# A change to a kernel

A Trainium2 kernel in raw Bass. Each change is traced through the code before it is run; then its result is given, and at the end why.

## The inputs

From the reference program:

~~~python
kernel_name = 'mk_adaln_ffn_d1_seqx_r2_4aee00'
~~~

The reference program's inputs, by name, type and shape:

~~~text
x: float32 [4, 1024, 1024]
fside_BxSxS_0: float32 [4, 1024, 1024]
cond_512: float32 [4, 256]
L0_cond_w: float32 [1024]
L0_cond_u: float32 [1024]
L0_ffn_w_r: float32 [1024]
L0_ffn_b_r: float32 []
L0_ffn_w1: float32 [1024, 4096]
L0_ffn_b1: float32 [4096]
L0_ffn_w2: float32 [4096, 1024]
L0_ffn_b2: float32 [1024]
~~~

## The kernel

This version passes the check below. Parts that the changes do not touch are left out, as marked.

~~~python
# ... lines 1 to 5 stand in the diff
FP32R = mybir.dt.float32r
FP16 = mybir.dt.float16
INT32 = mybir.dt.int32
UINT32 = mybir.dt.uint32
ALU = mybir.AluOpType
ACT = mybir.ActivationFunctionType
AXIS_X = mybir.AxisListType.X
P = 128
E30 = float(np.exp(np.float32(30.0)))
DEN_FLOOR = 1e-8
PERIOD = 6
FIRST = 1
def timetable(n_tiles, n_blocks):
# ... lines 19 to 29 stand in the diff
        slots[base + 5] += [("divide_b", i), ("keep", i)]
    end = FIRST + PERIOD * n_tiles
    slots[end] += [("score_part", n_tiles - 1), ("score", 0)]
    slots[end + 1] += [("score_rows", 0), ("rank_a", 0)]
    slots[end + 2] += [("rank_b", 0)]
    slots[end + 3] += [("one_hot", 0)]
    slots[end + 4] += [("choose", 0), ("fetch", 0)]
    for j in range(n_blocks):
# ... lines 38 to 54 stand in the diff
    return steps
def wkv_ffn(nc, x, kv, cond, w, u, w_r, b_r, w1, b1, w2, b2, y_rows, out):
    B, T, C = x.shape
    F = w1.shape[1]
    K = T // 2
    NT, NC, NB = T // P, C // P, K // P
    LOT = 1024
    LT = LOT // P
    UNITS = 2 * LT * (F // LOT)
    assert (NT, NC, NB, LT, UNITS) == (8, 8, 4, 8, 64)
    TILES = B * NC
    RING = 4
    LEAD = RING - 1
    STEPS = timetable(NC, NB)
# ... lines 69 to 71 left out
    UNIT_CREDIT, HID_CREDIT, ACC_CREDIT, OUT_CREDIT = 1, 2, 2, 1
    with ExitStack() as ctx:
        def sb(name, shape, dtype=FP32):
            return ctx.enter_context(nc.sbuf_tensor(name, shape, dtype))
        def ps(name, shape):
            return ctx.enter_context(nc.psum_tensor(name, shape, FP32))
        def sem(name):
            return ctx.enter_context(nc.semaphore(name))
        w_raw = sb("w_raw", [P, 2, LT, 2 * P])
        w_hi = [sb(f"w_hi{k}", [P, LT, P], FP32R) for k in range(RING)]
        w_lo = [sb(f"w_lo{k}", [P, LT, P], FP32R) for k in range(RING)]
        x_hi = sb("x_hi", [P, NC, K], FP32R)
        x_lo = sb("x_lo", [P, NC, K], FP32R)
        h_hi = sb("h_hi", [P, LT, K], FP32R)
        h_lo = sb("h_lo", [P, LT, K], FP32R)
# ... lines 87 to 104 stand in the diff
        tok_i = gate[:, K:K + NT].bitcast(INT32)
        slot_id = sb("slot_id", [P, K], FP16)
        tok_id = sb("tok_id", [P, NT], FP16)
# ... lines 108 to 114 stand in the diff
        dec_w = sb("dec_w", [P, NC])
        tf = sb("tf", [P, B])
        dec_f = sb("dec_f", [P, B])
        inv_c = sb("inv_c", [P, B])
        dec = sb("dec", [P, NC])
        inv_c_now = sb("inv_c_now", [P, 1])
        parts = sb("parts", [P, NT, NC])
        score = sb("score", [P, 2, NT])
        counts = sb("counts", [P, NT, 3])
        rank = sb("rank", [P, NT])
        row_base = sb("row_base", [P, 1])
        idx_y = sb("idx_y", [P, NB], UINT32)
        idx_next = sb("idx_next", [P, NB], UINT32)
        idx_now = sb("idx_now", [P, NB], UINT32)
        bank = [ps(f"bank{k}", [P, K]) for k in range(2)]
        kT = ps("kT", [P, T])
        denT = ps("denT", [P, T])
        numT = ps("numT", [P, T])
        chosen = numT[:, 0:NB]
# ... lines 134 to 137 left out
        const_dve = sem("const_dve")
        raw_loaded = [sem(f"raw_loaded{k}") for k in range(2)]
        hi_split = sem("hi_split")
        lo_split = sem("lo_split")
        unit_done = sem("unit_done")
# ... lines 143 to 153 stand in the diff
        ek_done = sem("ek_done")
        ekv_done = sem("ekv_done")
        gate_done = sem("gate_done")
        decay_set = sem("decay_set")
        den_step = sem("den_step")
        den_done = sem("den_done")
        num_step = sem("num_step")
        num_done = sem("num_done")
        denT_done = sem("denT_done")
# ... lines 163 to 169 stand in the diff
        score_rows_done = sem("score_rows_done")
        count_step = sem("count_step")
        hot_step = sem("hot_step")
# ... lines 173 to 175 left out
        row_fetched = [sem(f"row_fetched{j}") for j in range(NB)]
# ... lines 177 to 179 left out
        x_row_loaded = [sem(f"x_row_loaded{j}") for j in range(NB)]
        outT_done = sem("outT_done")
        out_done = sem("out_done")
        scattered = sem("scattered")
        pool_passed = sem("pool_passed")
        def wait(eng, semaphore, count):
            if not (isinstance(count, int) and count <= 0):
# ... lines 187 to 192 stand in the diff
        def _(sp):
            for k, vec in enumerate((w, u, b2)):
                sp.dma_start(vec_rows[k * NC:(k + 1) * NC, :], vec.rearrange("(t p) -> t p", p=P)).then_inc(const_loaded, 16)
            sp.dma_start(vec_rows[3 * NC:NV, :], b1.rearrange("(t p) -> t p", p=P)).then_inc(const_loaded, 16)
            sp.dma_start(cond_all, cond.partition_broadcast(P)).then_inc(const_loaded, 16)
            sp.dma_start(wr_row[:], w_r.partition_broadcast(P)).then_inc(const_loaded, 16)
            sp.dma_start(br_col[:], b_r.partition_broadcast(P)).then_inc(const_loaded, 16)
            def met():
                sp.wait_ge(const_loaded, 16 * 7)
            def load_weights(b, pair):
                lot, r = divmod(2 * pair, 2 * LT)
                if r < LT:
                    src = w1[:, lot * LOT + r * P:lot * LOT + (r + 2) * P]
                else:
                    src = w2[lot * LOT:(lot + 1) * LOT, (r - LT) * P:(r - LT + 2) * P]
                wait(sp, lo_split, UNITS * b + 2 * pair - 2)
                sp.dma_start(w_raw[:, pair % 2], src.rearrange("(k p) n -> p k n", p=P)).then_inc(raw_loaded[pair % 2], 16)
            def front_step(step, i, fb):
                n = NC * fb + i
                cs = slice(i * P, (i + 1) * P)
# ... lines 213 to 226 stand in the diff
                        for j in range(NB):
# ... lines 228 to 234 stand in the diff
            def kv_b(fb):
                return of_batch(kv.rearrange("b t c -> (b t) c"), fb)
            def x_b(fb):
# ... lines 238 to 248 stand in the diff
                        if pair < UNITS // 2:
                            load_weights(b, pair)
                        else:
                            load_weights(b + 1, pair - UNITS // 2)
                    if front:
                        for step, i in STEPS[s]:
                            front_step(step, i, b + 1)
            with sp.Fori(0, B - 1) as b:
# ... lines 257 to 264 stand in the diff
            pe.sem_inc(outT_done, OUT_CREDIT)
            pe.wait_ge(const_loaded, 16 * 7)
            pe.wait_ge(const_pool, 2)
            nc.tensor.transpose(kT[:, 0:NV], vec_rows, ident[0:NV, 0:NV]).then_inc(const_pe, 1)
            def turn(dst, src, count, ready):
# ... lines 270 to 291 stand in the diff
                elif step == "choose":
                    pe.wait_ge(hot_step, 9 * fb + 9)
                    for j in range(NB):
                        for t in range(NT):
                            last = nc.tensor.matmul(chosen[:, j:j + 1], one_hot[:, t, j * P:(j + 1) * P],
                                                    tok_id[:, t:t + 1], start=(t == 0), stop=(t == NT - 1))
                    last.then_inc(chosen_done, 1)
                elif step == "take_rows":
                    pe.wait_ge(row_fetched[i], 16 * (fb + 1))
                    if i == 0:
                        pe.wait_ge(exp_done, 3 * NC * (fb + 1))
                    elif i == 1:
                        pe.wait_ge(idx_step, 3 * fb + 2)
                    else:
                        pe.wait_ge(x_split, NB * fb + i - 1)
                    turn(kT if i % 2 == 0 else numT, lambda k: quad[:, i, k * P:(k + 1) * P], NC, rowT_done)
            for step, i in PROLOGUE:
                front_step(step, i, 0)
            def unit(b, s):
                lot, r = divmod(s, 2 * LT)
                hidden = LT * (F // LOT) * b + LT * lot
                k_hi, k_lo = w_hi[s % RING], w_lo[s % RING]
                if r < 2:
                    pe.wait_ge(acc_done, ACC_CREDIT + hidden - 1 + r)
                elif r < LT + 2:
                    pe.wait_ge(gelu_done, hidden + r - 1)
                else:
                    pe.wait_ge(acc_done, ACC_CREDIT + hidden + r - LT - 1)
                if s == 0:
                    pe.wait_ge(x_split, NB * (b + 1))
                pe.wait_ge(lo_split, UNITS * b + s + 1)
                m_hi, m_lo = (x_hi, x_lo) if r < LT else (h_hi, h_lo)
                for k in range(LT):
# ... lines 325 to 328 left out
                    last = nc.tensor.matmul(bank[s % 2][:], k_lo[:, k, :], m_hi[:, k, :], start=False, stop=(k == LT - 1))
                last.then_inc(unit_done, 1)
            def output_back(b, front):
                pe.wait_ge(acc_done, ACC_CREDIT + LT * (F // LOT) * (b + 1))
                if front:
                    pe.wait_ge(x_split, NB * (b + 2))
                for j in range(NB):
                    if j == 3:
                        pe.wait_ge(out_done, OUT_CREDIT + NB * b + 1)
# ... lines 338 to 349 left out
        def _(act):
            act.wait_ge(const_dve, 1)
            nc.scalar.activation(dec_w[:], w_col, ACT.Exp).then_inc(const_act, 1)
            act.wait_ge(const_act, 1)
            nc.scalar.activation(dec_w[:], dec_w[:], ACT.Exp, scale=-1.0).then_inc(const_act, 1)
            act.wait_ge(const_dve, 2)
            nc.scalar.activation(tf[:], tf[:], ACT.Exp, scale=-1.0).then_inc(const_act, 1)
            def split_hi(b, s):
                pair = s // 2
                wait(act, unit_done, UNIT_CREDIT + UNITS * b + s - LEAD)
                act.wait_ge(raw_loaded[pair % 2], 16 * (UNITS // 4 * b + pair // 2 + 1))
                nc.scalar.activation(w_hi[s % RING][:], w_raw[:, pair % 2, :, (s % 2) * P:(s % 2 + 1) * P],
# ... lines 362 to 382 stand in the diff
                    src = kT if i % 2 == 0 else numT
                    nc.scalar.activation(x_hi[:, :, i * P:(i + 1) * P], src[:].rearrange("p (c r) -> p c r", r=P),
# ... lines 385 to 393 stand in the diff
                    if s + LEAD < UNITS:
                        split_hi(b, s + LEAD)
                    elif front:
                        split_hi(b + 1, s + LEAD - UNITS)
                    if r < LT:
                        m = LT * (F // LOT) * b + LT * lot + r
                        act.wait_ge(unit_done, UNIT_CREDIT + UNITS * b + s + 1)
                        act.wait_ge(hid_done, HID_CREDIT + m - 1)
                        nc.scalar.activation(h_raw[:, r % 2, :], bank[s % 2][:], ACT.Gelu_apprx_tanh,
                                             bias=b1_col[:, LT * lot + r:LT * lot + r + 1]).then_inc(gelu_done, 1)
                    if front:
                        for step, i in STEPS[s]:
                            front_step(step, i, b + 1)
# ... lines 407 to 410 left out
        def _(dve):
            dve.sem_inc(hid_done, HID_CREDIT)
            dve.sem_inc(acc_done, ACC_CREDIT)
            dve.sem_inc(out_done, OUT_CREDIT)
            dve.wait_ge(const_pe, 1)
            nc.vector.tensor_copy(cols[:], kT[:, 0:NV]).then_inc(const_dve, 1)
            nc.vector.tensor_reduce(tf[:], cond_all, AXIS_X, ALU.add).then_inc(const_dve, 1)
            dve.wait_ge(const_act, 3)
            nc.vector.tensor_scalar(tf[:], tf[:], 1.0, None, ALU.add).then_inc(const_dve, 1)
            dve.wait_ge(const_dve, 3)
            nc.vector.reciprocal(tf[:], tf[:]).then_inc(const_dve, 1)
            dve.wait_ge(const_dve, 4)
            nc.vector.tensor_scalar(dec_f[:], tf[:], 0.5, 0.5, ALU.mult, ALU.add).then_inc(const_dve, 1)
# ... lines 424 to 437 stand in the diff
                done = RANK_OPS * fb + (3 * tiles[0] - 1 if tiles[0] else 0)
                for t in tiles:
# ... lines 440 to 457 stand in the diff
                        nc.vector.tensor_scalar(inv_c_now[:], inv_c[:, bass.ds(fb, 1)], 1.0, None,
                                                ALU.mult).then_inc(decay_set, 1)
# ... lines 460 to 506 stand in the diff
                    nc.vector.tensor_reduce(score[:, 0, :], parts[:], AXIS_X, ALU.add).then_inc(score_step, 1)
                    dve.wait_ge(score_step, 3 * fb + 1)
                    nc.vector.tensor_scalar(score[:, 1, :], score[:, 0, :], br_col[:, 0:1], None,
                                            ALU.add).then_inc(score_step, 1)
                    dve.wait_ge(score_step, 3 * fb + 2)
                    dve.wait_ge(numT_done, NC * (fb + 1))
                    nc.vector.tensor_copy(nf[:].rearrange("p (t c) -> p t c", c=P),
                                          score[:, 1, :].unsqueeze(2).to_broadcast([P, NT, P])).then_inc(score_step, 1)
                elif step == "rank_a":
                    dve.wait_ge(score_rows_done, fb + 1)
                    rank_tiles(fb, range(0, NT // 2))
                elif step == "rank_b":
                    rank_tiles(fb, range(NT // 2, NT))
                elif step == "one_hot":
# ... lines 521 to 527 stand in the diff
                elif step == "choose":
                    dve.wait_ge(chosen_done, fb + 1)
                    wait(dve, idx_copied, fb)
                    nc.vector.tensor_copy(idx_y[:], chosen).then_inc(idx_step, 1)
                    nc.vector.tensor_scalar(idx_next[:], chosen, row_base[:, 0:1], None, ALU.add).then_inc(idx_step, 1)
                    dve.wait_ge(idx_step, 3 * fb + 2)
                    nc.vector.tensor_scalar(row_base[:], row_base[:], float(T), None, ALU.add).then_inc(idx_step, 1)
                elif step == "take_rows":
                    dve.wait_ge(x_hi_done, NB * fb + i + 1)
                    src = kT if i % 2 == 0 else numT
                    rows = slice(i * P, (i + 1) * P)
                    nc.vector.tensor_tensor(x_lo[:, :, rows], src[:].rearrange("p (c r) -> p c r", r=P),
# ... lines 540 to 545 stand in the diff
                    if r < LT:
                        m = LT * (F // LOT) * b + LT * lot + r
                        dve.wait_ge(gelu_done, m + 1)
                        nc.vector.tensor_copy(h_hi[:, r, :], h_raw[:, r % 2, :]).then_inc(hid_hi_done, 1)
                        dve.wait_ge(hid_hi_done, m + 1)
                        nc.vector.tensor_tensor(h_lo[:, r, :], h_raw[:, r % 2, :], h_hi[:, r, :].bitcast(FP32),
# ... lines 552 to 561 stand in the diff
                for j in range(NB):
                    dve.wait_ge(outT_done, OUT_CREDIT + NB * b + j + 1)
                    dve.wait_ge(x_row_loaded[j], 16 * (b + 1))
                    nc.vector.tensor_tensor(x_row[:, j, :], (denT, kT, numT, denT)[j][:], x_row[:, j, :],
                                            ALU.add).then_inc(out_done, 1)
            with dve.Fori(0, B - 1) as b:
                batch(b, True)
            batch(B - 1, False)
        @block.gpsimd
        def _(pool):
            nc.gpsimd.memset(ident[:], 0.0).then_inc(const_pool, 1)
            pool.wait_ge(const_pool, 1)
            nc.gpsimd.affine_select(out=ident[:], in_=ident[:], compare_op=ALU.not_equal, fill=1.0, base=0,
                                    pattern=[[-1, P]], channel_multiplier=1).then_inc(const_pool, 1)
            nc.gpsimd.memset(before[:], 1.0).then_inc(const_pool, 1)
            nc.gpsimd.iota(iota_i, pattern=[[1, K]], base=0, channel_multiplier=0).then_inc(const_pool, 1)
            nc.gpsimd.iota(tok_i, pattern=[[P, NT]], base=0, channel_multiplier=1).then_inc(const_pool, 1)
            pool.wait_ge(const_pool, 3)
            nc.gpsimd.affine_select(out=before[:], in_=before[:], compare_op=ALU.is_gt, fill=0.0, base=0,
                                    pattern=[[-1, P]], channel_multiplier=1).then_inc(const_pool, 1)
            def passed():
                pool.sem_inc(pool_passed, 1)
            def split_lo(b, s):
                pair = s // 2
                pool.wait_ge(hi_split, UNITS * b + s + 1)
                nc.gpsimd.tensor_tensor(w_lo[s % RING][:], w_raw[:, pair % 2, :, (s % 2) * P:(s % 2 + 1) * P],
# ... lines 588 to 614 stand in the diff
                            out=quad[:, j, :], out_offset=None, in_=y_rows,
                            in_offset=bass.IndirectOffsetOnAxis(ap=idx_y[:, j:j + 1], axis=0),
                        ).then_inc(row_fetched[j], 16)
            def fetch_x_rows(fb):
                wait(pool, scattered, 16 * NB * fb)
                pool.wait_ge(idx_step, 3 * fb + 2)
                passed()
                nc.gpsimd.tensor_copy(idx_now[:], idx_next[:]).then_inc(idx_copied, 1)
                pool.wait_ge(idx_copied, fb + 1)
                passed()
                for j in range(NB):
                    nc.gpsimd.indirect_dma_start(
                        out=x_row[:, j, :], out_offset=None, in_=x_rows,
                        in_offset=bass.IndirectOffsetOnAxis(ap=idx_now[:, j:j + 1], axis=0),
                    ).then_inc(x_row_loaded[j], 16)
# ... lines 630 to 665 stand in the diff
_INS = ["x", "fside_BxSxS_0", "cond_512", "L0_cond_w", "L0_cond_u", "L0_ffn_w_r", "L0_ffn_b_r",
        "L0_ffn_w1", "L0_ffn_b1", "L0_ffn_w2", "L0_ffn_b2"]
def kernel(**inputs):
    import numpy as _np
    import concourse.bacc as _bacc
    from concourse import mybir as _mybir
    from concourse.bass_utils import run_bass_kernel_spmd as _run
    nc = _bacc.Bacc("TRN2", target_bir_lowering=False, num_devices=1, dynamic_dma_scratch_size=4096)
    arrays, args = {}, []
    for name in _INS:
# ... lines 676 to 679 left out
        args.append(nc.dram_tensor(f"in_{name}", a.shape, _mybir.dt.from_np(a.dtype), kind="ExternalInput").ap())
    B, T, C = arrays["in_x"].shape
# ... lines 682 to 686 left out
~~~

## The check

Each version is built for the chip and then run in the instruction-level simulator with its race detector on. The run must end, and the outputs must be finite and agree with the reference within bounds. A version can fail by a data race, a semaphore race, a deadlock, NaN or inf, wrong values, a read of memory that it has not written, or a refusal by the build. The simulator fills memory that was never written with NaN and refuses most reads of bytes that still belong to an earlier tile. The race detector takes semaphore waits and drains, with what follows from them, as order. Queue order serves between TensorE's matmuls and transposes, except in the row-tile case below; on another engine it does not order a compute instruction's write after an earlier compute instruction's read, whatever the distance. It also counts as data races, when nothing orders them, two engines on one PSUM bank and 32-partition quadrant, reads included; two matmuls from different row tiles of one tiling mode into one bank and quadrant; and two Pool instructions in which different Q7 cores both read or both write the same 16 partitions, the cores being counted from each operand's start partition. A wait on an engine's compute instruction covers its earlier compute instructions. Most reads of SBUF or PSUM bytes last written under another tensor's name are refused, padding included.

## Change 1, to the kernel above

~~~diff
--- before.py
+++ after.py
@@ -1,5 +1,6 @@
 import numpy as np
 from contextlib import ExitStack
+from types import SimpleNamespace
 import concourse.bass as bass
 from concourse import mybir
 FP32 = mybir.dt.float32
@@ -19,11 +20,12 @@
     slots = [[] for _ in range(64)]
     for i in range(n_tiles):
         base = FIRST + PERIOD * i
-        slots[base - 3 if i else 0].append(("load", i))
+        if i:
+            slots[base - 3].append(("load", i))
         slots[base] += [("keys", i), ("weigh", i)]
         if i:
             slots[base].append(("score_part", i - 1))
-        slots[base + 1].append(("den_scans", i))
+        slots[base + 1] += [("clamp", i), ("den_scans", i)]
         slots[base + 2].append(("num_scans", i))
         slots[base + 3] += [("num_sum", i), ("den_back", i)]
         slots[base + 4] += [("num_back", i), ("divide_a", i)]
@@ -38,17 +40,19 @@
         slots[56 + j].append(("take_rows", j))
     return slots
 def prologue_steps(n_tiles, n_blocks):
-    steps = [("load", 0), ("keys", 0)]
+    steps = [("load", 0), ("load", 1), ("keys", 0), ("weigh", 0), ("clamp", 0)]
     for i in range(n_tiles):
         if i + 1 < n_tiles:
-            steps.append(("load", i + 1))
-        steps.append(("weigh", i))
+            steps += [("keys", i + 1), ("weigh", i + 1)]
+        if i + 2 < n_tiles:
+            steps.append(("load", i + 2))
+        steps += [("den_scans", i), ("den_back", i)]
         if i + 1 < n_tiles:
-            steps.append(("keys", i + 1))
-        steps.append(("den_scans", i))
+            steps.append(("clamp", i + 1))
+        steps += [(s, i) for s in ("num_scans", "num_back", "divide_a", "divide_b")]
         if i:
             steps.append(("score_part", i - 1))
-        steps += [(s, i) for s in ("den_back", "num_scans", "num_sum", "num_back", "divide_a", "divide_b", "keep")]
+        steps.append(("keep", i))
     steps.append(("score_part", n_tiles - 1))
     steps += [(s, 0) for s in ("score", "score_rows", "rank_a", "rank_b", "one_hot", "choose", "fetch")]
     steps += [("take_rows", j) for j in range(n_blocks)]
@@ -87,18 +91,25 @@
         h_raw = sb("h_raw", [P, 2, K])
         acc = sb("acc", [P, NC, K])
         x_row = sb("x_row", [P, NB, C])
-        kv_in = sb("kv_in", [P, NT, P])
-        x_in = sb("x_in", [P, NT, P])
+        def front_buffers(kv_in, x_in, gate, quad, sums, ry):
+            ek, v, euk, ekv = (quad[:, k, :] for k in range(4))
+            df, db, nf, nb = (sums[:, k, :] for k in range(4))
+            return SimpleNamespace(kv_in=kv_in, x_in=x_in, gate=gate, ek=ek, v=v, euk=euk, ekv=ekv,
+                                   df=df, db=db, nf=nf, nb=nb, rec=ry[0], y=ry[1])
+        tiles_in = sb("tiles_in", [P, 2, NT, P])
         gate = sb("gate", [P, T])
         quad = sb("quad", [P, 4, T])
-        ek, v, euk, ekv = (quad[:, k, :] for k in range(4))
-        df = sb("df", [P, T])
-        db = sb("db", [P, T])
-        nf = sb("nf", [P, T])
-        nb = sb("nb", [P, T])
+        sums = sb("sums", [P, 4, T])
         ry = sb("ry", [P, 2, T])
-        rec, y = ry[:, 0, :], ry[:, 1, :]
         one_hot = ry[:, :, :].rearrange("p a t -> p (a t)").bitcast(FP16).rearrange("p (t k) -> p t k", k=K)
+        even = front_buffers(tiles_in[:, 0], tiles_in[:, 1], gate[:, :], quad, sums, (ry[:, 0, :], ry[:, 1, :]))
+        spare = w_raw[:, :, :, :].rearrange("p a (h t) k -> p (a h) (t k)", h=2)
+        odd = front_buffers(spare[:, 0].rearrange("p (t c) -> p t c", c=P), spare[:, 1].rearrange("p (t c) -> p t c", c=P),
+                            spare[:, 2], acc[:, :, :].rearrange("p (a t) k -> p a (t k)", a=4), x_row,
+                            (spare[:, 3], h_raw[:, :, :].rearrange("p a k -> p (a k)")))
+        def buffers(fb, i):
+            return odd if isinstance(fb, int) and i % 2 else even
+        nf, db = even.nf, even.db
         ident = sb("ident", [P, P])
         before = sb("before", [P, P])
         iota_i = gate[:, 0:K].bitcast(INT32)
@@ -108,7 +119,7 @@
         wr_row = sb("wr_row", [P, C])
         br_col = sb("br_col", [P, 1])
         NV = 3 * NC + F // P
-        cond_all = nf[:, :].rearrange("p (b c) -> p b c", b=B)
+        cond_all = nf.rearrange("p (b c) -> p b c", b=B)
         vec_rows = db[0:NV, 0:P]
         cols = sb("cols", [P, NV])
         w_col, u_col, b2_col, b1_col = cols[:, 0:NC], cols[:, NC:2 * NC], cols[:, 2 * NC:3 * NC], cols[:, 3 * NC:]
@@ -143,11 +154,10 @@
         gelu_done = sem("gelu_done")
         hid_hi_done = sem("hid_hi_done")
         hid_done = sem("hid_done")
-        acc_init = sem("acc_init")
         acc_done = sem("acc_done")
-        kv_loaded = sem("kv_loaded")
-        x_loaded = sem("x_loaded")
-        x_copied = sem("x_copied")
+        kv_loaded = [sem(f"kv_loaded{k}") for k in range(2)]
+        x_loaded = [sem(f"x_loaded{k}") for k in range(2)]
+        x_copied = [sem(f"x_copied{k}") for k in range(2)]
         keys_done = sem("keys_done")
         exp_done = sem("exp_done")
         gate_exp = sem("gate_exp")
@@ -163,7 +173,7 @@
         numT_done = sem("numT_done")
         rec_step = sem("rec_step")
         y_done = sem("y_done")
-        y_stored = sem("y_stored")
+        y_stored = [sem(f"y_stored{k}") for k in range(2)]
         yw_done = sem("yw_done")
         part_done = sem("part_done")
         score_step = sem("score_step")
@@ -187,6 +197,12 @@
                 eng.wait_ge(semaphore, count)
         def known(eng, count):
             return count if isinstance(count, int) else eng.snap(count)
+        def tiles_free(fb, n):
+            return n - 1 if isinstance(fb, int) else n
+        def last_here(fb, i):
+            if isinstance(fb, int):
+                return i % 2, i // 2
+            return (i - 1) % 2, NC // 2 * fb + (i + 1) // 2
         RANK_OPS = 3 * NT - 1
         block = ctx.enter_context(nc.Block())
         @block.sync
@@ -213,14 +229,17 @@
                 if step == "load":
                     kv_src = kv_b(fb)[:, :, cs]
                     x_src = x_b(fb)[:, :, cs]
-                    n, n_copied = known(sp, n), known(sp, 16 * n)
+                    f = buffers(fb, i)
+                    free = tiles_free(fb, n)
+                    parity, n_copied = last_here(fb, i)
+                    n, n_copied = known(sp, free), known(sp, 16 * n_copied)
                     met()
                     wait(sp, keys_done, n)
-                    sp.dma_start(kv_in[:], kv_src).then_inc(kv_loaded, 16)
+                    sp.dma_start(f.kv_in, kv_src).then_inc(kv_loaded[i % 2], 16)
                     met()
                     wait(sp, gate_exp, n)
-                    wait(sp, x_copied, n_copied)
-                    sp.dma_start(x_in[:], x_src).then_inc(x_loaded, 16)
+                    wait(sp, x_copied[parity], n_copied)
+                    sp.dma_start(f.x_in, x_src).then_inc(x_loaded[i % 2], 16)
                 elif step == "keep":
                     y_dst = y_rows.rearrange("(t p) c -> p t c", p=P)[:, :, cs]
                     if i == 0:
@@ -228,7 +247,7 @@
                             wait(sp, row_fetched[j], 16 * fb)
                     met()
                     sp.wait_ge(y_done, n + 1)
-                    sp.dma_start(y_dst, y.rearrange("p (t c) -> p t c", c=P)).then_inc(y_stored, 16)
+                    sp.dma_start(y_dst, buffers(fb, i).y.rearrange("p (t c) -> p t c", c=P)).then_inc(y_stored[i % 2], 16)
             def of_batch(rows, fb):
                 start = fb * T if isinstance(fb, int) else sp.snap(fb * T)
                 return rows[bass.ds(start, T), :].rearrange("(t p) c -> p t c", p=P)
@@ -238,11 +257,17 @@
                 return of_batch(x_rows, fb)
             for k, (step, i) in enumerate(PROLOGUE):
                 front_step(step, i, 0)
-                if (step, i) == ("load", 1):
+                if (step, i) == ("keep", NC - 1):
+                    sp.wait_ge(keys_done, NC)
+                    sp.wait_ge(gate_exp, NC)
+                    sp.wait_ge(x_copied[1], 16 * (NC // 2))
                     load_weights(0, 0)
+                    sp.wait_ge(part_done, NC)
                     load_weights(0, 1)
             load_weights(0, 2)
             def batch(b, front):
+                if front:
+                    front_step("load", 0, b + 1)
                 for s in range(UNITS):
                     if s % 2 == 0 and (front or s // 2 + 3 < UNITS // 2):
                         pair = s // 2 + 3
@@ -257,8 +282,9 @@
                 batch(b, True)
             batch(B - 1, False)
             sp.wait_ge(scattered, 16 * NB * B)
-            sp.wait_ge(x_copied, 16 * TILES)
-            sp.wait_ge(y_stored, 16 * TILES)
+            for k in range(2):
+                sp.wait_ge(x_copied[k], 16 * (TILES // 2))
+                sp.wait_ge(y_stored[k], 16 * (TILES // 2))
         @block.tensor
         def _(pe):
             pe.sem_inc(unit_done, UNIT_CREDIT)
@@ -270,22 +296,35 @@
                 for k in range(count):
                     last = nc.tensor.transpose(dst[:, k * P:(k + 1) * P], src(k), ident[:])
                 last.then_inc(ready, 1)
+            def turn_sum(dst, sources, ready):
+                for k in range(NT):
+                    for a, src in enumerate(sources):
+                        last = nc.tensor.matmul(dst[:, k * P:(k + 1) * P], src[:, k * P:(k + 1) * P], ident[:],
+                                                start=(a == 0), stop=(a == len(sources) - 1))
+                last.then_inc(ready, 1)
             def front_step(step, i, fb):
                 n = NC * fb + i
+                f = buffers(fb, i)
                 if step == "keys":
-                    pe.wait_ge(kv_loaded, 16 * (n + 1))
+                    pe.wait_ge(kv_loaded[i % 2], 16 * (NC // 2 * fb + i // 2 + 1))
                     wait(pe, exp_done, 3 * n)
                     if i == 0 and not isinstance(fb, int):
                         pe.wait_ge(out_done, OUT_CREDIT + NB * (fb - 1))
                     if isinstance(n, int) and n == 0:
                         pe.wait_ge(const_dve, 1)
-                    turn(kT, lambda k: kv_in[:, k, :], NT, keys_done)
+                    turn(kT, lambda k: f.kv_in[:, k, :], NT, keys_done)
+                elif step == "den_back" and isinstance(fb, int):
+                    pe.wait_ge(den_step, 3 * n + 3)
+                    turn_sum(denT, (f.df, f.db), denT_done)
+                elif step == "num_back" and isinstance(fb, int):
+                    pe.wait_ge(num_step, 4 * n + 4)
+                    turn_sum(numT, (f.nf, f.nb, f.euk), numT_done)
                 elif step == "den_back":
                     pe.wait_ge(den_done, n + 1)
-                    turn(denT, lambda k: df[:, k * P:(k + 1) * P], NT, denT_done)
+                    turn(denT, lambda k: f.df[:, k * P:(k + 1) * P], NT, denT_done)
                 elif step == "num_back":
                     pe.wait_ge(num_done, n + 1)
-                    turn(numT, lambda k: nf[:, k * P:(k + 1) * P], NT, numT_done)
+                    turn(numT, lambda k: f.nf[:, k * P:(k + 1) * P], NT, numT_done)
                 elif step == "score_rows":
                     pe.wait_ge(score_step, 3 * fb + 3)
                     turn(denT, lambda k: nf[:, k * P:(k + 1) * P], NT, score_rows_done)
@@ -362,21 +401,25 @@
                                      ACT.Copy).then_inc(hi_split, 1)
             def front_step(step, i, fb):
                 n = NC * fb + i
+                f = buffers(fb, i)
                 if step == "weigh":
                     act.wait_ge(keys_done, n + 1)
-                    wait(act, num_done, n)
+                    if isinstance(fb, int):
+                        wait(act, numT_done, n - 1)
+                    else:
+                        act.wait_ge(num_done, n)
                     if i == 0:
                         wait(act, rowT_done, NB * fb)
-                    nc.scalar.activation(ek, kT[:], ACT.Exp).then_inc(exp_done, 1)
-                    nc.scalar.activation(v, kT[:], ACT.Copy).then_inc(exp_done, 1)
-                    nc.scalar.activation(euk, kT[:], ACT.Exp, bias=u_col[:, i:i + 1]).then_inc(exp_done, 1)
+                    nc.scalar.activation(f.ek, kT[:], ACT.Exp).then_inc(exp_done, 1)
+                    nc.scalar.activation(f.v, kT[:], ACT.Copy).then_inc(exp_done, 1)
+                    nc.scalar.activation(f.euk, kT[:], ACT.Exp, bias=u_col[:, i:i + 1]).then_inc(exp_done, 1)
                     x_dst = out_rows[bass.ds(fb * T, T), i * P:(i + 1) * P].rearrange("(t p) c -> p t c", p=P)
-                    act.wait_ge(x_loaded, 16 * (n + 1))
-                    act.dma_start(x_dst, x_in[:]).then_inc(x_copied, 16)
-                    wait(act, y_done, n)
+                    act.wait_ge(x_loaded[i % 2], 16 * (NC // 2 * fb + i // 2 + 1))
+                    act.dma_start(x_dst, f.x_in).then_inc(x_copied[i % 2], 16)
+                    wait(act, y_done, tiles_free(fb, n))
                     if isinstance(n, int) and n == 0:
-                        act.wait_ge(const_dve, 13)
-                    nc.scalar.activation(gate[:], x_in[:].rearrange("p t c -> p (t c)"), ACT.Exp,
+                        act.wait_ge(const_dve, 15)
+                    nc.scalar.activation(f.gate, f.x_in.rearrange("p t c -> p (t c)"), ACT.Exp,
                                          scale=-1.0).then_inc(gate_exp, 1)
                 elif step == "take_rows":
                     act.wait_ge(rowT_done, NB * fb + i + 1)
@@ -385,9 +428,11 @@
                                          ACT.Copy).then_inc(x_hi_done, 1)
             for step, i in PROLOGUE:
                 front_step(step, i, 0)
-                if (step, i) == ("weigh", 2):
-                    for s in range(LEAD):
-                        split_hi(0, s)
+                if step == "score":
+                    split_hi(0, 0)
+                    split_hi(0, 1)
+                elif step == "one_hot":
+                    split_hi(0, 2)
             def batch(b, front):
                 for s in range(UNITS):
                     lot, r = divmod(s, 2 * LT)
@@ -424,14 +469,15 @@
             nc.vector.tensor_scalar(inv_c[:], tf[:], 0.2, 0.8, ALU.mult, ALU.add).then_inc(const_dve, 1)
             dve.wait_ge(const_dve, 6)
             nc.vector.reciprocal(inv_c[:], inv_c[:]).then_inc(const_dve, 1)
-            nc.vector.memset(db[:, T - 1:T], 0.0).then_inc(const_dve, 1)
-            nc.vector.memset(nb[:, T - 1:T], 0.0).then_inc(const_dve, 1)
+            for f in (even, odd):
+                nc.vector.memset(f.db[:, T - 1:T], 0.0).then_inc(const_dve, 1)
+                nc.vector.memset(f.nb[:, T - 1:T], 0.0).then_inc(const_dve, 1)
             nc.vector.memset(counts[:], 0.0).then_inc(const_dve, 1)
             nc.vector.memset(row_base[:], 0.0).then_inc(const_dve, 1)
             dve.wait_ge(const_pool, 5)
             nc.vector.tensor_copy(slot_id[:], iota_i).then_inc(const_dve, 1)
             nc.vector.tensor_copy(tok_id[:], tok_i).then_inc(const_dve, 1)
-            dve.wait_ge(const_dve, 13)
+            dve.wait_ge(const_dve, 15)
             def count(out, in0, scalar, op, t):
                 nc.vector.tensor_scalar(out, in0, scalar, 0.0, op, ALU.add, accum_out=t).then_inc(count_step, 1)
             def rank_tiles(fb, tiles):
@@ -440,18 +486,23 @@
                     col = score[:, 1, t:t + 1]
                     if t:
                         wait(dve, count_step, done)
-                        count(df[:, 0:t * P], denT[:, 0:t * P], col, ALU.is_ge, counts[:, t, 0:1])
+                        count(even.df[:, 0:t * P], denT[:, 0:t * P], col, ALU.is_ge, counts[:, t, 0:1])
                         done = done + 1
                     wait(dve, count_step, done)
-                    count(df[:, t * P:T], denT[:, t * P:T], col, ALU.is_gt, counts[:, t, 1:2])
+                    count(even.df[:, t * P:T], denT[:, t * P:T], col, ALU.is_gt, counts[:, t, 1:2])
                     done = done + 1
                     dve.wait_ge(count_step, done)
-                    nc.vector.scalar_tensor_tensor(df[:, t * P:(t + 1) * P], denT[:, t * P:(t + 1) * P], col, before[:],
+                    nc.vector.scalar_tensor_tensor(even.df[:, t * P:(t + 1) * P], denT[:, t * P:(t + 1) * P], col, before[:],
                                                    ALU.is_equal, ALU.mult, accum_out=counts[:, t, 2:3]).then_inc(count_step, 1)
                     done = done + 1
             def front_step(step, i, fb):
                 n = NC * fb + i
-                if step == "den_scans":
+                f = buffers(fb, i)
+                free = tiles_free(fb, n)
+                if step == "clamp":
+                    dve.wait_ge(exp_done, 3 * n + 1)
+                    nc.vector.tensor_scalar(f.ek, f.ek, E30, None, ALU.min).then_inc(ek_done, 1)
+                elif step == "den_scans":
                     if i == 0:
                         nc.vector.tensor_scalar(dec[:], dec_w[:], dec_f[:, bass.ds(fb, 1)], None,
                                                 ALU.mult).then_inc(decay_set, 1)
@@ -460,47 +511,50 @@
                     decay = dec[:, i:i + 1].to_broadcast([P, T])
                     dve.wait_ge(decay_set, 2 * fb + 2)
                     dve.wait_ge(ek_done, n + 1)
-                    wait(dve, denT_done, n)
-                    nc.vector.tensor_tensor_scan(df[:], decay, ek, 0.0, ALU.mult, ALU.add).then_inc(den_step, 1)
-                    nc.vector.tensor_tensor_scan(db[:, T - 2::-1], ek[:, T - 1:0:-1], decay[:, 0:T - 1], 0.0,
+                    wait(dve, denT_done, free)
+                    nc.vector.tensor_tensor_scan(f.df, decay, f.ek, 0.0, ALU.mult, ALU.add).then_inc(den_step, 1)
+                    nc.vector.tensor_tensor_scan(f.db[:, T - 2::-1], f.ek[:, T - 1:0:-1], decay[:, 0:T - 1], 0.0,
                                                  ALU.add, ALU.mult).then_inc(den_step, 1)
                     dve.wait_ge(den_step, 3 * n + 1)
                     dve.wait_ge(exp_done, 3 * n + 3)
-                    nc.vector.scalar_tensor_tensor(df[:], euk, E30, df[:], ALU.min, ALU.add).then_inc(den_step, 1)
-                    dve.wait_ge(den_step, 3 * n + 3)
-                    nc.vector.tensor_tensor(df[:], df[:], db[:], ALU.add).then_inc(den_done, 1)
+                    nc.vector.scalar_tensor_tensor(f.df, f.euk, E30, f.df, ALU.min, ALU.add).then_inc(den_step, 1)
+                    if not isinstance(fb, int):
+                        dve.wait_ge(den_step, 3 * n + 3)
+                        nc.vector.tensor_tensor(f.df, f.df, f.db, ALU.add).then_inc(den_done, 1)
                 elif step == "num_scans":
                     decay = dec[:, i:i + 1].to_broadcast([P, T])
                     dve.wait_ge(ekv_done, n + 1)
-                    wait(dve, numT_done, n)
-                    nc.vector.tensor_tensor_scan(nf[:], decay, ekv, 0.0, ALU.mult, ALU.add).then_inc(num_step, 1)
-                    nc.vector.tensor_tensor_scan(nb[:, T - 2::-1], ekv[:, T - 1:0:-1], decay[:, 0:T - 1], 0.0,
+                    wait(dve, numT_done, free)
+                    nc.vector.tensor_tensor_scan(f.nf, decay, f.ekv, 0.0, ALU.mult, ALU.add).then_inc(num_step, 1)
+                    nc.vector.tensor_tensor_scan(f.nb[:, T - 2::-1], f.ekv[:, T - 1:0:-1], decay[:, 0:T - 1], 0.0,
                                                  ALU.add, ALU.mult).then_inc(num_step, 1)
-                    nc.vector.scalar_tensor_tensor(euk, euk, E30, v, ALU.min, ALU.mult).then_inc(num_step, 1)
+                    nc.vector.scalar_tensor_tensor(f.euk, f.euk, E30, f.v, ALU.min, ALU.mult).then_inc(
+                        num_step, 2 if isinstance(fb, int) else 1)
                 elif step == "num_sum":
                     dve.wait_ge(num_step, 4 * n + 2)
-                    nc.vector.tensor_tensor(nf[:], nf[:], nb[:], ALU.add).then_inc(num_step, 1)
+                    nc.vector.tensor_tensor(f.nf, f.nf, f.nb, ALU.add).then_inc(num_step, 1)
                     dve.wait_ge(num_step, 4 * n + 4)
-                    nc.vector.tensor_tensor(nf[:], nf[:], euk, ALU.add).then_inc(num_done, 1)
+                    nc.vector.tensor_tensor(f.nf, f.nf, f.euk, ALU.add).then_inc(num_done, 1)
                 elif step == "divide_a":
                     dve.wait_ge(denT_done, n + 1)
                     dve.wait_ge(gate_done, n + 1)
-                    nc.vector.scalar_tensor_tensor(rec, denT[:], DEN_FLOOR, gate[:], ALU.max,
+                    nc.vector.scalar_tensor_tensor(f.rec, denT[:], DEN_FLOOR, f.gate, ALU.max,
                                                    ALU.mult).then_inc(rec_step, 1)
                     dve.wait_ge(rec_step, 3 * n + 1)
-                    nc.vector.reciprocal(rec[:, 0:T // 2], rec[:, 0:T // 2]).then_inc(rec_step, 1)
+                    nc.vector.reciprocal(f.rec[:, 0:T // 2], f.rec[:, 0:T // 2]).then_inc(rec_step, 1)
                 elif step == "divide_b":
-                    nc.vector.reciprocal(rec[:, T // 2:], rec[:, T // 2:]).then_inc(rec_step, 1)
+                    nc.vector.reciprocal(f.rec[:, T // 2:], f.rec[:, T // 2:]).then_inc(rec_step, 1)
                     dve.wait_ge(rec_step, 3 * n + 3)
                     dve.wait_ge(numT_done, n + 1)
-                    wait(dve, y_stored, 16 * n)
-                    wait(dve, yw_done, n)
+                    parity, n_stored = last_here(fb, i)
+                    wait(dve, y_stored[parity], 16 * n_stored)
+                    wait(dve, yw_done, free)
                     if i == 0:
                         wait(dve, chosen_done, fb)
-                    nc.vector.tensor_tensor(y, numT[:], rec, ALU.mult).then_inc(y_done, 1)
+                    nc.vector.tensor_tensor(f.y, numT[:], f.rec, ALU.mult).then_inc(y_done, 1)
                 elif step == "score_part":
                     dve.wait_ge(yw_done, n + 1)
-                    nc.vector.tensor_reduce(parts[:, :, i], rec.rearrange("p (t c) -> p t c", c=P), AXIS_X,
+                    nc.vector.tensor_reduce(parts[:, :, i], f.rec.rearrange("p (t c) -> p t c", c=P), AXIS_X,
                                             ALU.add).then_inc(part_done, 1)
                 elif step == "score":
                     dve.wait_ge(part_done, NC * (fb + 1))
@@ -521,7 +575,8 @@
                     dve.wait_ge(count_step, RANK_OPS * (fb + 1))
                     nc.vector.tensor_reduce(rank[:], counts[:], AXIS_X, ALU.add).then_inc(hot_step, 1)
                     dve.wait_ge(hot_step, 9 * fb + 1)
-                    dve.wait_ge(y_stored, 16 * NC * (fb + 1))
+                    for k in range(2):
+                        dve.wait_ge(y_stored[k], 16 * (NC // 2) * (fb + 1))
                     for t in range(NT):
                         nc.vector.tensor_scalar(one_hot[:, t, :], slot_id[:], rank[:, t:t + 1], None,
                                                 ALU.is_equal).then_inc(hot_step, 1)
@@ -540,6 +595,8 @@
                                             x_hi[:, :, rows].bitcast(FP32), ALU.subtract).then_inc(x_split, 1)
             for step, i in PROLOGUE:
                 front_step(step, i, 0)
+            dve.sem_inc(den_done, NC)
+            dve.sem_inc(num_done, NC)
             def batch(b, front):
                 for s in range(UNITS):
                     lot, r = divmod(s, 2 * LT)
@@ -552,10 +609,14 @@
                                                 ALU.subtract).then_inc(hid_done, 1)
                     else:
                         dve.wait_ge(unit_done, UNIT_CREDIT + UNITS * b + s + 1)
-                        if s == LT:
-                            dve.wait_ge(acc_init, b + 1)
-                        nc.vector.tensor_tensor(acc[:, r - LT, :], acc[:, r - LT, :], bank[s % 2][:],
-                                                ALU.add).then_inc(acc_done, 1)
+                        if lot == 0:
+                            if r == LT:
+                                dve.wait_ge(outT_done, OUT_CREDIT + NB * b)
+                            nc.vector.tensor_scalar(acc[:, r - LT, :], bank[s % 2][:], b2_col[:, r - LT:r - LT + 1], None,
+                                                    ALU.add).then_inc(acc_done, 1)
+                        else:
+                            nc.vector.tensor_tensor(acc[:, r - LT, :], acc[:, r - LT, :], bank[s % 2][:],
+                                                    ALU.add).then_inc(acc_done, 1)
                     if front:
                         for step, i in STEPS[s]:
                             front_step(step, i, b + 1)
@@ -588,27 +649,26 @@
                                         w_hi[s % RING][:].bitcast(FP32), ALU.subtract).then_inc(lo_split, 1)
             def front_step(step, i, fb):
                 n = NC * fb + i
-                if step == "weigh":
-                    pool.wait_ge(exp_done, 3 * n + 1)
-                    passed()
-                    nc.gpsimd.tensor_scalar(ek, ek, E30, 0.0, ALU.min, ALU.max).then_inc(ek_done, 1)
+                f = buffers(fb, i)
+                if step == "clamp":
                     pool.wait_ge(ek_done, n + 1)
                     pool.wait_ge(exp_done, 3 * n + 2)
-                    nc.gpsimd.tensor_tensor(ekv, ek, v, ALU.mult).then_inc(ekv_done, 1)
+                    nc.gpsimd.tensor_tensor(f.ekv, f.ek, f.v, ALU.mult).then_inc(ekv_done, 1)
                     pool.wait_ge(gate_exp, n + 1)
                     pool.wait_ge(decay_set, 2 * fb + 2)
                     passed()
-                    nc.gpsimd.tensor_scalar(gate[:], gate[:], inv_c_now[:, 0:1], inv_c_now[:, 0:1], ALU.mult,
+                    nc.gpsimd.tensor_scalar(f.gate, f.gate, inv_c_now[:, 0:1], inv_c_now[:, 0:1], ALU.mult,
                                             ALU.add).then_inc(gate_done, 1)
                 elif step == "keep":
                     pool.wait_ge(y_done, n + 1)
-                    nc.gpsimd.tensor_tensor(rec.rearrange("p (t c) -> p t c", c=P), y.rearrange("p (t c) -> p t c", c=P),
+                    nc.gpsimd.tensor_tensor(f.rec.rearrange("p (t c) -> p t c", c=P), f.y.rearrange("p (t c) -> p t c", c=P),
                                             wr_row[:, i * P:(i + 1) * P].unsqueeze(1).to_broadcast([P, NT, P]),
                                             ALU.mult).then_inc(yw_done, 1)
                 elif step == "fetch":
                     pool.wait_ge(idx_step, 3 * fb + 2)
-                    pool.wait_ge(y_stored, 16 * NC * (fb + 1))
-                    pool.wait_ge(num_done, NC * (fb + 1))
+                    for k in range(2):
+                        pool.wait_ge(y_stored[k], 16 * (NC // 2) * (fb + 1))
+                    pool.wait_ge(numT_done, NC * (fb + 1))
                     passed()
                     for j in range(NB):
                         nc.gpsimd.indirect_dma_start(
@@ -630,36 +690,34 @@
             def store_rows(b):
                 for j in range(NB):
                     pool.wait_ge(out_done, OUT_CREDIT + NB * b + j + 1)
-                    pool.wait_ge(x_copied, 16 * NC * (b + 1))
+                    for k in range(2):
+                        pool.wait_ge(x_copied[k], 16 * (NC // 2) * (b + 1))
                     passed()
                     nc.gpsimd.indirect_dma_start(
                         out=out_rows, out_offset=bass.IndirectOffsetOnAxis(ap=idx_now[:, j:j + 1], axis=0),
                         in_=x_row[:, j, :], in_offset=None,
                     ).then_inc(scattered, 16)
             pool.wait_ge(const_dve, 1)
-            pool.wait_ge(const_dve, 13)
+            pool.wait_ge(const_dve, 15)
             for step, i in PROLOGUE:
                 front_step(step, i, 0)
-                if (step, i) == ("weigh", 2):
-                    for s in range(LEAD):
-                        split_lo(0, s)
-            fetch_x_rows(0)
+                if step == "score":
+                    split_lo(0, 0)
+                    split_lo(0, 1)
+                elif step == "one_hot":
+                    split_lo(0, 2)
             def batch(b, front):
                 for s in range(UNITS):
                     if s + LEAD < UNITS:
                         split_lo(b, s + LEAD)
                     elif front:
                         split_lo(b + 1, s + LEAD - UNITS)
-                    if s == 3:
-                        pool.wait_ge(outT_done, OUT_CREDIT + NB * b)
-                        passed()
-                        nc.gpsimd.tensor_copy(acc[:], b2_col.unsqueeze(2).to_broadcast([P, NC, K])).then_inc(acc_init, 1)
+                    if s == 20:
+                        fetch_x_rows(b)
                     if front:
                         for step, i in STEPS[s]:
                             front_step(step, i, b + 1)
                 store_rows(b)
-                if front:
-                    fetch_x_rows(b + 1)
             with pool.Fori(0, B - 1) as b:
                 batch(b, True)
             batch(B - 1, False)
~~~

### Trace

1. Hunks in order.
- Import of `SimpleNamespace`.
- `timetable` and `prologue_steps`: "load" 0 leaves the slots, "clamp" becomes a step, and prologue tiles are pipelined two deep without "num_sum".
- Buffers: `even` keeps `gate`, `quad`, `sums`, `ry` and `tiles_in`; `odd` borrows `w_raw`, `acc`, `x_row` and `h_raw`.
- Semaphores: `kv_loaded`, `x_loaded`, `x_copied` and `y_stored` become pairs; `acc_init` goes.
- SP: loads use `tiles_free` and `last_here`; the first weight loads move behind `("keep", NC - 1)`.
- PE: `turn_sum` adds by matmul into `denT` and `numT` in the prologue.
- ACT: new waits and buffers; first `split_hi` calls later.
- DVE: two more memsets, clamp, no sum instructions for int `fb`, `num_step` by 2, bias folded into `acc`, `sem_inc(den_done, NC)` and `sem_inc(num_done, NC)`.
- Pool: clamp and `acc` fill removed; `fetch_x_rows` moves to `s == 20`.

2. Shapes. `w_raw` is 2*8*256 = 4096 floats per partition, so `spare` is four rows of 1024. `acc` is 8*512 = four rows, `x_row` four rows, and `h_raw` 2*512 = one row. Every access goes through the owning tensor's name. `tiles_in` replaces `kv_in` and `x_in`, and `sums` replaces four tensors of 1024, so space does not grow.

3. `const_dve`: cols 1, reduce 2, add 3, reciprocal 4, `dec_f` 5, `inv_c` 6 and 7, four memsets 8 to 11, `counts` 12, `row_base` 13, `slot_id` 14, `tok_id` 15. The waits on 15 agree.

4. Does borrowing `w_raw` collide with weights? `load_weights(0, 0)` overwrites rows 0 and 1 after `keys_done` 8, `gate_exp` 8 and `x_copied[1]` 64, which end all odd reads of `kv_in` and `x_in`. `load_weights(0, 1)` follows `part_done` 8, which comes after the last gate and rec reads. Both are closed.

5. Are `acc`, `h_raw` and `x_row` free in time? The first GELU needs unit 0, which needs `x_split` 4, hence fetched rows, hence `y_stored[k]` 64 for both k. The first `acc` write needs unit 8. `fetch_x_rows(0)` waits for `idx_step` 2, which follows every DVE read and `numT_done` 8. For later batches, `dve.wait_ge(outT_done, OUT_CREDIT + NB * b)` protects `acc`, and `scattered` protects `idx_now` and `x_row`.

6. `turn_sum`: each 128-column group finishes its two or three matmuls before the next group's `start` clears the bank bits, so no partial sum is lost. SBUF operands and PSUM output are legal. `denT` of tile i is rewritten after `den_step` 3i+3, and that DVE instruction follows `divide_a` of i-1. `numT` is likewise rewritten after `num_step` 4i+4, with 1+1+2 = 4 increments per tile.

7. Deadlock question, tiles 0 to 2. keys 1 waits `exp_done` 3, weigh 1 waits `y_done` 0, load 2 waits `keys_done` 1, `gate_exp` 1 and `x_copied[0]` 16, and weigh 2 waits `numT_done` 1. `num_back` 0's own wait needs only `num_scans` 0, whose own wait is for `ekv_done` 1 from Pool's clamp 0. Tile 7 repeats this with `numT_done` 6, so no cycle appears. After the prologue the added 8 in `den_done` and `num_done` matches 9 for the first real tile.

8. Which waits left with the DVE sums? In `den_scans` the lines `dve.wait_ge(den_step, 3 * n + 3)` and the `den_done` addition now stand under `if not isinstance(fb, int)`. In the prologue `fb` is 0, so that wait is gone. It also ordered the preceding `scalar_tensor_tensor(f.df, f.euk, E30, f.df, ...)`, which reads `f.euk`.

9. Who writes `euk` next? `num_scans` issues `scalar_tensor_tensor(f.euk, f.euk, E30, f.v, ALU.min, ALU.mult)` on DVE, in place. For tile 0 this is a write to `quad[:, 2, :]` after the read in step 8. Queue order on DVE does not order a write after an earlier read under the stated check, and intervening instructions do not help.

10. Does another wait cover the read? DVE between the two has clamp 1, with `exp_done` 4, and `num_scans` 0, with `ekv_done` 1; `wait(dve, numT_done, -1)` is skipped.
- `exp_done` 4 is ACT's weigh 1, which waits `keys_done` 2; PE's keys 1 waits `exp_done` 3 and `kv_loaded[1]`. No `den_step` occurs there.
- `ekv_done` 1 is Pool's clamp 0, behind `ek_done` 1 and `exp_done` 2; both can precede the read.
- PE waits `den_step` 3 in `den_back` 0, but DVE waits for `denT_done` 1 only in `divide_a` 0, after the write.

11. Middle tile 3: `num_scans` waits `numT_done` 2, that is `num_back` 1, which precedes `den_back` 3 on PE. `exp_done` 13 comes from weigh 4, which waits `numT_done` 3 (`num_back` 2) and follows gate work needing at most `y_done` 2. `ekv_done` 4 does not depend on `den_step` 12. Tile 7 has no clamp after it and waits `numT_done` 6 and `ekv_done` 8, both independent of `den_step` 24. The read therefore stays unordered in every prologue tile.

12. `load` 0 for `fb` 1 writes the even `x_in`, which tile 6's copy reads. `last_here` gives parity 1 and 64, which is tile 7's copy, so `x_copied[0]` 64 is not awaited by SP. Both copies issue from ACT with 128 partitions, and the Trainium skill's DMA page says the increment is a strongly ordered write that lands after every earlier write from that SDMA engine. On the chip that covers tile 6 where both use all 16 engines; whether the detector credits it is left open. It comes later than step 9 in any case.

13. `then_inc(num_step, 2)` on a DVE instruction: the skill's overview lists compute increments as by 1, while the code already uses larger amounts only through `sem_inc`. A refusal is possible but not established.

14. Weighing: steps 8 to 11 hold on every schedule, from tile 0 on, because no semaphore path leads from the `euk` read to the `euk` write. Values would likely still come out right, as the operations are elementwise. Step 12 is a later possibility and step 13 a weak one. The forecast is a data race on `euk` between two DVE instructions in the prologue.

Verdict before the run: it fails with a data race (chance of passing: 9 in 100).

### Result

The version passed the check.

## Why change 1 passed

A near version failed with a semaphore race:

~~~text
SemaphoreRace: PE (I-503) waits for semaphore $114 kv_loaded >= 16, which can be met by SP (I-60) (incremented it to 16) and also by SP (I-64) (incremented it to 32): on hardware the wait may pass after either.
~~~

From that version to this one (the hunks that bear on the fault; 8 others are left out):

~~~diff
--- before.py
+++ after.py
@@ -156,7 +156,7 @@
         hid_done = sem("hid_done")
         acc_done = sem("acc_done")
-        kv_loaded = sem("kv_loaded")
-        x_loaded = sem("x_loaded")
-        x_copied = sem("x_copied")
+        kv_loaded = [sem(f"kv_loaded{k}") for k in range(2)]
+        x_loaded = [sem(f"x_loaded{k}") for k in range(2)]
+        x_copied = [sem(f"x_copied{k}") for k in range(2)]
         keys_done = sem("keys_done")
         exp_done = sem("exp_done")
@@ -200,4 +200,8 @@
         def tiles_free(fb, n):
             return n - 1 if isinstance(fb, int) else n
+        def last_here(fb, i):
+            if isinstance(fb, int):
+                return i % 2, i // 2
+            return (i - 1) % 2, NC // 2 * fb + (i + 1) // 2
         RANK_OPS = 3 * NT - 1
         block = ctx.enter_context(nc.Block())
@@ -228,12 +232,13 @@
                     f = buffers(fb, i)
                     free = tiles_free(fb, n)
-                    n, n_copied = known(sp, free), known(sp, 16 * free)
+                    parity, n_copied = last_here(fb, i)
+                    n, n_copied = known(sp, free), known(sp, 16 * n_copied)
                     met()
                     wait(sp, keys_done, n)
-                    sp.dma_start(f.kv_in, kv_src).then_inc(kv_loaded, 16)
+                    sp.dma_start(f.kv_in, kv_src).then_inc(kv_loaded[i % 2], 16)
                     met()
                     wait(sp, gate_exp, n)
-                    wait(sp, x_copied, n_copied)
-                    sp.dma_start(f.x_in, x_src).then_inc(x_loaded, 16)
+                    wait(sp, x_copied[parity], n_copied)
+                    sp.dma_start(f.x_in, x_src).then_inc(x_loaded[i % 2], 16)
                 elif step == "keep":
                     y_dst = y_rows.rearrange("(t p) c -> p t c", p=P)[:, :, cs]
@@ -301,5 +307,5 @@
                 f = buffers(fb, i)
                 if step == "keys":
-                    pe.wait_ge(kv_loaded, 16 * (n + 1))
+                    pe.wait_ge(kv_loaded[i % 2], 16 * (NC // 2 * fb + i // 2 + 1))
                     wait(pe, exp_done, 3 * n)
                     if i == 0 and not isinstance(fb, int):
@@ -409,6 +415,6 @@
                     nc.scalar.activation(f.euk, kT[:], ACT.Exp, bias=u_col[:, i:i + 1]).then_inc(exp_done, 1)
                     x_dst = out_rows[bass.ds(fb * T, T), i * P:(i + 1) * P].rearrange("(t p) c -> p t c", p=P)
-                    act.wait_ge(x_loaded, 16 * (n + 1))
-                    act.dma_start(x_dst, f.x_in).then_inc(x_copied, 16)
+                    act.wait_ge(x_loaded[i % 2], 16 * (NC // 2 * fb + i // 2 + 1))
+                    act.dma_start(x_dst, f.x_in).then_inc(x_copied[i % 2], 16)
                     wait(act, y_done, tiles_free(fb, n))
                     if isinstance(n, int) and n == 0:
~~~

The delicate place is the double load: with `return n - 1 if isinstance(fb, int) else n`, load 1 asks for `keys_done` 0, which `wait` skips, so the kv loads of tiles 0 and 1 are in flight together. In the near version both raised `kv_loaded`. PE's `kv_loaded >= 16` could then be met by I-60 or I-64, which raise it to 16 and to 32 and so are those two loads.

The rule comes from the message, and the Trainium skill's DMA page agrees: one semaphore per in-flight slot, since increments of two DMAs can mix. Here `kv_loaded[i % 2]` gives each slot its own count, and PE waits for `16 * (NC // 2 * fb + i // 2 + 1)`. For tile 0 that is 16 on `kv_loaded[0]`. Its next increment, load 2, waits for `keys_done` 1, which PE raises only after passing that wait. Tile 7 waits for 64 on `kv_loaded[1]`.

`x_loaded[i % 2]` holds likewise: load 2 waits for `x_copied[0]` 16, from the copy ACT issues after its own wait. In the loop, load n waits for `keys_done` n before its kv load and for `gate_exp` n before its x load, so nothing overlaps.

The trace in hindsight. Steps 8 to 11 turned the missing `den_step` 3n+3 wait into a race on `euk`, and step 14 made that the forecast, which was wrong. Recounting finds no printed wait that orders that read before the in-place write, yet the run reported nothing. Why is not shown; a detector exemption for an instruction that also reads what it writes would be a guess. The step assumed that the stated rule fires here. The pass does not prove the order on a chip, though both accesses are elementwise on one engine.

No step checked the `kv_loaded` or `x_loaded` counts, although step 1 listed the pairs and step 10 named `kv_loaded[1]`; `tiles_free` returning `n - 1` shows two loads in flight and hence the risk that the split closes.

Step 12 is right that `x_copied[0]` 64 is not awaited directly by SP before the next batch's load 0. The version passed with this; the strongly ordered increment on the same 16 engines covers it on the chip. Step 13's doubt fell: the increment by 2 built and ran.

To carry over. When a single-buffered DMA load becomes double-buffered, check for each wait whether two loads in flight raise the same semaphore, and that the next increment of each slot's semaphore is ordered after the wait on the previous one, or after the increments which that wait counts.
